# A change to a kernel

A Trainium2 kernel in raw Bass. Each change is traced through the code before it is run; then its result is given, and at the end why.

## The inputs

From the reference program:

~~~python
kernel_name = 'mk_macaron_d2_jaxref_r8_a1f1e8'
~~~

The reference program's inputs, by name, type and shape:

~~~text
L0_attn_x: float32 [4, 1024, 128]
L0_attn_Wq: float32 [128, 128]
L0_attn_Wk: float32 [128, 128]
L0_attn_Wv: float32 [128, 128]
L0_attn_Wo: float32 [128, 128]
L0_ffn_Wr: float32 [128, 4]
L0_ffn_br: float32 [4]
L0_ffn_We1: float32 [4, 128, 512]
L0_ffn_be1: float32 [4, 512]
L0_ffn_We2: float32 [4, 512, 128]
L0_ffn_be2: float32 [4, 128]
L1_attn_Wq: float32 [128, 128]
L1_attn_bq: float32 [128]
L1_attn_Wk: float32 [128, 128]
L1_attn_bk: float32 [128]
L1_attn_Wv: float32 [128, 128]
L1_attn_bv: float32 [128]
L1_attn_Wo: float32 [128, 128]
L1_attn_bo: float32 [128]
L1_attn_beta: float32 [16]
L1_attn_t: float32 [16]
L1_attn_ln_w: float32 [128]
L1_attn_ln_b: float32 [128]
L1_ffn_w_gate: float32 [128, 8]
L1_ffn_w_g: float32 [8, 128, 176]
L1_ffn_w_u: float32 [8, 128, 176]
L1_ffn_w_d: float32 [8, 176, 128]
~~~

## The kernel

This version passes the check below. Parts that the changes do not touch are left out, as marked.

~~~python
from contextlib import ExitStack
import numpy as np
import concourse.bass as bass
from concourse import mybir
F32 = mybir.dt.float32
BF16 = mybir.dt.bfloat16
I32 = mybir.dt.int32
ALU = mybir.AluOpType
ACT = mybir.ActivationFunctionType
AX = mybir.AxisListType
P = 128
B, T, D = 4, 1024, 128
H, DH = 16, 8
TOK = B * T
NT = TOK // P
TT = T // P
HEADS = B * H
CH = 512
# ... lines 19 to 27 left out
RING = 4
SIGN_OFF = 0x7FFFFFFF
class Chain:
    def __init__(self, eng, sem, base=0):
        self.eng, self.sem, self.n = eng, sem, base
# ... lines 33 to 36 left out
class Mem:
    def __init__(self, nc, ctx, tag):
        self.nc, self.ctx, self.tag, self.sems = nc, ctx, tag, []
    def sb(self, name, shape, dt=F32):
        return self.ctx.enter_context(self.nc.sbuf_tensor(f"{self.tag}_{name}", shape, dt))
    def ps(self, name, shape, dt=F32):
        return self.ctx.enter_context(self.nc.psum_tensor(f"{self.tag}_{name}", shape, dt))
    def sem(self, name):
        self.sems.append(self.ctx.enter_context(self.nc.semaphore(f"{self.tag}_{name}")))
        return self.sems[-1]
    def clear_sems(self):
# ... lines 48 to 50 left out
        with self.nc.Block() as block:
            @block.gpsimd
            def _(pool):
                for a, b in zip(starts, ends):
                    self.nc.gpsimd.sem_clear(range(a, b))
def ln_transposed(nc, tag, X, XNT, ident, add_to_x=False):
    with ExitStack() as ctx:
# ... lines 58 to 65 left out
        pt = m.ps("pt", [P, 2, CH])
        stats_done, mv_done, ve_ready, lnv, rs_ready = (m.sem(x) for x in ("stats", "mvs", "ve", "lnv", "rsr"))
        dve_chain, xn_ready, turned, evacuated = (m.sem(x) for x in ("chain", "xnr", "turned", "evac"))
        x_added = m.sem("xadd")
        with nc.Block() as block:
            @block.vector
            def _(dve):
# ... lines 73 to 95 left out
            if add_to_x:
                @block.gpsimd
                def _(pool):
# ... lines 99 to 106 left out
            def _(act):
# ... lines 108 to 118 left out
            def _(pe):
                with pe.Fori(0, NT // 8) as i:
                    for g in range(2):
                        pe.wait_ge(xn_ready, 8 * i + 4 * g + 4)
                        pe.wait_ge(evacuated, 2 * i)
                        for q in range(4):
                            last = nc.tensor.transpose(pt[:, g, q * P:(q + 1) * P], xn[:, g, q, :], ident[:])
# ... lines 126 to 133 left out
def ffn0(nc, tag, X, XNT, ident, rank, w):
    with ExitStack() as ctx:
# ... lines 136 to 143 left out
        top = m.sb("top", [P, NT])
# ... lines 145 to 151 left out
        loaded, routed, chain, mask_ready = (m.sem(x) for x in ("loaded", "routed", "chain", "mask"))
        h_done, relu_done, y_done, added = (m.sem(x) for x in ("h", "relu", "y", "added"))
        with nc.Block() as block:
            @block.sync
            def _(sp):
# ... lines 157 to 163 left out
            def _(pe):
                pe.wait_ge(loaded, 96)
                for k in range(NT):
                    last = nc.tensor.matmul(psr[:, k, :], XNT[:, k * P:(k + 1) * P], wr[:], start=True, stop=True)
# ... lines 168 to 174 left out
                def output(c, e):
                    s = E0 * c + e
                    pe.wait_ge(relu_done, FT0 * s + FT0)
                    if e >= 2:
                        pe.wait_ge(added, 4 * (s - 1))
                    elif not isinstance(c, int):
                        pe.wait_ge(added, 4 * (s - 1))
                    for q in range(4):
                        for j in range(FT0):
                            last = nc.tensor.matmul(psy[:, e % 2, q, :], hid[:, e % 2, j, q * P:(q + 1) * P],
                                                    w2[:, e * FT0 + j, :], start=(j == 0), stop=(j == FT0 - 1))
                    last.then_inc(y_done, 1)
# ... lines 187 to 196 left out
            def _(act):
# ... lines 198 to 213 left out
            def _(dve):
# ... lines 215 to 237 left out
def ffn1(nc, tag, X, XNT, ident, rank, w):
    with ExitStack() as ctx:
# ... lines 240 to 247 left out
        top = m.sb("top", [P, NT])
# ... lines 249 to 257 left out
        identb = m.sb("identb", [P, P], BF16)
# ... lines 259 to 265 left out
        loaded, ident_ready, routed, chain, e2 = (m.sem(x) for x in ("loaded", "identb", "routed", "chain", "e2"))
# ... lines 267 to 269 left out
        with nc.Block() as block:
            @block.sync
            def _(sp):
# ... lines 273 to 278 left out
            def _(pool):
                nc.gpsimd.memset(gate3[:], 0.0).then_inc(cleared, 1)
            @block.tensor
            def _(pe):
                pe.wait_ge(loaded, 80)
                pr_out = psg[:, 0, 0:NT * E1].rearrange("p (k e) -> p k e", e=E1)
                for k in range(NT):
                    last = nc.tensor.matmul(pr_out[:, k, :], XNT[:, k * P:(k + 1) * P], wgate[:],
# ... lines 287 to 290 left out
                for c in range(NCH):
# ... lines 292 to 294 left out
                    for q in range(4):
                        last = nc.tensor.transpose(out[0:96, q * P:(q + 1) * P], gate3[:, 4 * c + q, :], identb[:])
# ... lines 297 to 313 left out
                def output(c, first):
                    pe.wait_ge(hid_done, KT1 * c + KT1)
                    if not first:
                        pe.wait_ge(added, 4 * c)
                    for q in range(4):
                        for k in range(KT1):
                            last = nc.tensor.matmul(psy[:, 0, q, :], hid[:, k, q * P:(q + 1) * P], wd[:, k, :],
                                                    start=(k == 0), stop=(k == KT1 - 1))
                    last.then_inc(y_done, 1)
# ... lines 323 to 328 left out
            def _(act):
# ... lines 330 to 347 left out
            def _(dve):
                nc.vector.tensor_copy(identb[:], ident[:]).then_inc(ident_ready, 1)
                dve.wait_ge(routed, 1)
                link = Chain(dve, chain)
                link(nc.vector.tensor_copy(score[:], psg[:, 0, 0:NT * E1].rearrange("p (k e) -> p k e", e=E1)))
                first_argmax(link, nc, one1, score, top, pref, eq, rank, E1)
                link(nc.vector.scalar_tensor_tensor(rest[:], one1[:], -3.0e38, score[:], ALU.mult, ALU.add))
                first_argmax(link, nc, one2, rest, top2, pref, eq, rank, E1)
                nc.vector.tensor_tensor(pr[:, 0, :], top2[:], top[:], ALU.subtract).then_inc(e2, 1)
# ... lines 357 to 398 left out
def project(nc, tag, XNT, V, qd, kd, w, biased, ones):
    with ExitStack() as ctx:
# ... lines 401 to 406 left out
        parts = m.sb("parts", [P, 2, SPLIT, CH], BF16)
        r1 = m.sb("r1", [P, 2, CH])
        psq = m.ps("psq", [P, 2, CH])
        psv = m.ps("psv", [P, 4, D])
        loaded, q_done, hi_done, r1_done, mid_done, lo_done = (
            m.sem(x) for x in ("loaded", "qd", "hi", "r1", "mid", "lo"))
        stored = [m.sem("stored_q"), m.sem("stored_k")]
        v_done, v_out, ones_set = m.sem("vd"), m.sem("vo"), m.sem("ones")
        loads = 6 if biased else 3
        with nc.Block() as block:
            @block.sync
            def _(sp):
# ... lines 419 to 425 left out
                with sp.Fori(0, B) as b:
                    for half in range(2):
                        for n, dst in enumerate((qd, kd)):
                            sp.wait_ge(lo_done, 4 * b + 2 * half + n + 1)
                            for s in range(SPLIT):
                                sp.dma_start(dst[s, bass.ds(b * H, H), :, half * CH:(half + 1) * CH],
# ... lines 432 to 436 left out
            def _(pe):
                pe.wait_ge(loaded, 16 * loads)
                def chunk(c, first):
                    for n, wT in enumerate((wqT, wkT)):
                        if not first:
                            pe.wait_ge(r1_done, 2 * c - 1 + n)
                        nc.tensor.matmul(psq[:, n, :], wT[:], XNT[:, bass.ds(c * CH, CH)], start=True, stop=True)\
# ... lines 444 to 447 left out
                for c in range(NCH):
                    if c:
                        pe.wait_ge(v_out, 4 * c)
                    for q in range(4):
                        last = nc.tensor.matmul(psv[:, q, :], XNT[:, (4 * c + q) * P:(4 * c + q + 1) * P], wvT[:],
                                                start=True, stop=True)
                    last.then_inc(v_done, 1)
            @block.scalar
            def _(act):
# ... lines 457 to 470 left out
            def _(dve):
# ... lines 472 to 486 left out
                for c in range(NCH):
                    dve.wait_ge(v_done, c + 1)
                    for q in range(4):
                        b, t = c // 2, (4 * c + q) % TT
# ... lines 491 to 498 left out
def project_out(nc, tag, X, F, ident, w, normed):
    with ExitStack() as ctx:
# ... lines 501 to 513 left out
        ptr = m.ps("ptr", [P, 2, CH])
        psy = m.ps("psy", [P, 2, CH])
        loaded, turned, copied, y_done, added, chain, ve_ready, lnv, st, ag, p1, p2 = (
            m.sem(x) for x in ("loaded", "turned", "copied", "yd", "added", "chain", "ve", "lnv", "st", "ag", "p1", "p2"))
        loads = 4 if normed else 1
        with nc.Block() as block:
            @block.sync
            def _(sp):
# ... lines 522 to 527 left out
            def _(pe):
                pe.wait_ge(loaded, 16 * loads)
                def turn(k):
                    if k >= 2:
                        pe.wait_ge(copied, k - 1)
                    nc.tensor.transpose(ptr[:, k % 2, 0:P], F[k], ident[:]).then_inc(turned, 1)
# ... lines 534 to 543 left out
            def _(act):
# ... lines 545 to 549 left out
                if normed:
# ... lines 551 to 553 left out
                    nc.scalar.activation(rs[:], rs[:], ACT.Exp, scale=-0.5).then_inc(lnv, 1)
            @block.vector
            def _(dve):
# ... lines 557 to 566 left out
                with dve.Fori(0, NT) as i:
                    nc.vector.bn_stats(stats[:, i, :], y[:, i, :]).then_inc(st, 1)
                dve.wait_ge(st, NT)
                for i in range(NT):
                    nc.vector.bn_aggr(mv[:, i, :], stats[:, i, :]).then_inc(ag, 1)
                dve.wait_ge(ag, NT)
                nc.vector.tensor_scalar(ve[:], mv[:, :, 1], LN_EPS, None, ALU.add).then_inc(ve_ready, 1)
                dve.wait_ge(ve_ready, 1)
                dve.wait_ge(lnv, 2)
                link = Chain(dve, chain)
                link(nc.vector.tensor_tensor(t1[:], rs[:], rs[:], ALU.mult))
                link(nc.vector.tensor_tensor(t2[:], t1[:], ve[:], ALU.mult))
                link(nc.vector.tensor_scalar(t1[:], t2[:], -0.5, 1.5, ALU.mult, ALU.add))
                link(nc.vector.tensor_tensor(t2[:], rs[:], t1[:], ALU.mult))
                with dve.Fori(0, NT) as k:
                    nc.vector.tensor_scalar(y[:, k, :], y[:, k, :], mv[:, k, 0:1], t2[:, bass.ds(k, 1)],
                                            ALU.subtract, ALU.mult).then_inc(p1, 1)
                dve.wait_ge(p1, NT)
                lwb = lw[:].unsqueeze(1).broadcast_to([P, NT, D])
                lbb = lb[:].unsqueeze(1).broadcast_to([P, NT, D])
                link(nc.vector.tensor_tensor(y[:], y[:], lwb, ALU.mult))
                link(nc.vector.tensor_tensor(X[:], X[:], lbb, ALU.add))
                link(nc.vector.tensor_tensor(X[:], X[:], y[:], ALU.add))
        m.clear_sems()
def load_stacks(eng, Q, K, qd, kd, g, sem):
    for i in range(SPLIT):
        rows = slice(i * SPLIT * DH, (i + 1) * SPLIT * DH)
        eng.dma_start(Q[rows, :], qd[:, g]).then_inc(sem, 16)
        eng.dma_start(K[rows, :], kd[i, g].unsqueeze(0).broadcast_to([SPLIT, DH, T])).then_inc(sem, 16)
STACK_DMAS = 2 * SPLIT
def clear_stacks(eng, Qs, Ks, sem):
    n = 0
    for Q in Qs:
        eng.memset(Q[64:96, :], 0.0).then_inc(sem, 1)
        eng.memset(Q[96:128, :], 0.0).then_inc(sem, 1)
        n += 2
    for K in Ks:
        eng.memset(K[64:96, :], 0.0).then_inc(sem, 1)
        eng.memset(K[96:128, :], 1.0).then_inc(sem, 1)
        n += 2
    return n
def attend_causal(nc, tag, V, F, qd, kd, ident, masks):
    SLOTS = HEADS // 2
# ... lines 610 to 616 stand in the diff
        K = [m.sb(f"K{r}", [P, T], BF16) for r in range(2 * RING)]
        mask_nm = m.sb("mask_nm", [P, P], BF16)
# ... lines 619 to 625 stand in the diff
        rows = m.sb("rows", [2 * SPLIT * TT, P], BF16)
# ... lines 627 to 633 stand in the diff
            m.sem(x) for x in ("loaded", "identb", "cleared", "vhc", "negc"))
        stack_in = [m.sem(f"stack{r}") for r in range(RING)]
# ... lines 636 to 649 stand in the diff
            with eng.Fori(1, SLOTS // UNROLL) as it:
                for j in range(UNROLL):
                    body(it, j)
            for j in range(LT + 1):
                body(SLOTS // UNROLL, j)
        with nc.Block() as block:
            @block.gpsimd
            def _(pool):
                pool.wait_ge(cleared, clear_stacks(nc.gpsimd, Q, K, cleared))
                nc.gpsimd.memset(Vh[:], 0.0).then_inc(vh_cleared, 1)
                pool.wait_ge(vh_cleared, 1)
                def body(it, j):
                    s = at(it, j, LT)
                    if s is None:
                        return
                    if not (isinstance(s, int) and s < 2):
                        pool.wait_ge(pv_done, TT * (s - 1))
                    for u in range(2):
                        nc.gpsimd.tensor_copy(Vh[:, (j - LT) % 2, u, :, 0:DH + 1], V[:, 2 * s + u, :, :])\
                            .then_inc(vh_ready, 1)
                slots(pool, body)
            @block.sync
            def _(sp):
                sp.dma_start(mask_nm[:], masks[0]).then_inc(loaded, 16)
                sp.dma_start(mask_mn[:], masks[1]).then_inc(loaded, 16)
# ... lines 675 to 681 stand in the diff
                    sp.wait_ge(rows_sb, s + 1)
                    for u in range(2):
                        n = SPLIT * TT
                        sp.dma_start(Q[2 * r + u][ONES_ROW:ONES_ROW + SPLIT, :].rearrange("s (t n) -> s t n", n=P),
                                     rows[u * n:(u + 1) * n, :])\
                            .then_inc(rows_in[r], 16)
                load(0, 0, False)
                load(1, 1, False)
                for j in range(UNROLL):
                    load(j + 2, (j + 2) % RING, j + 2 >= RING)
                    send_rows(j, j)
                with sp.Fori(1, SLOTS // UNROLL - 1) as it:
                    for j in range(UNROLL):
                        load(UNROLL * it + j + 2, (j + 2) % RING, True)
                        send_rows(UNROLL * it + j, j)
                for j in range(UNROLL):
                    s = SLOTS - UNROLL + j
                    if s + 2 < SLOTS:
                        load(s + 2, (j + 2) % RING, True)
                    send_rows(s, j)
            @block.tensor
# ... lines 703 to 764 stand in the diff
                    if not (isinstance(s, int) and s < LT + 1):
                        pe.wait_ge(f_done, 2 * (s - LT))
                    nc.tensor.transpose(ptr[:].bitcast(BF16)[:, 0:P], neg[:], identb[:]).then_inc(rows_turned, 1)
                def turn_out(s, rows_before):
                    pe.wait_ge(o_sb, s + 1)
                    if rows_before is not None:
                        pe.wait_ge(rows_sb, rows_before + 1)
                    else:
                        pe.wait_ge(rows_sb, SLOTS)
                        pe.wait_ge(f_done, 2 * s)
                    for c in range(4):
                        last = nc.tensor.transpose(ptr[:, c * P:(c + 1) * P], osb[:, c * P:(c + 1) * P], ident[:])
                    last.then_inc(o_turned, 1)
                def body(it, j):
                    sm, sr, st, so = at(it, j, 0), at(it, j, 1), at(it, j, LT), at(it, j, LT + 1)
                    if sm is not None:
                        pe.wait_ge(stack_in[j % RING], PAIR_LOADS * (it + 1))
# ... lines 782 to 811 stand in the diff
                        act.wait_ge(o_turned, s)
# ... lines 813 to 822 stand in the diff
            def _(dve):
                nc.vector.tensor_copy(identb[:], ident[:]).then_inc(identb_ready, 1)
# ... lines 825 to 846 stand in the diff
                    if n == 0:
                        dve.wait_ge(o_turned, s + 1)
                        if not (isinstance(s, int) and s < 1):
                            dve.wait_ge(f_done, 2 * s)
                        nc.vector.reciprocal(rz[:], o[:, :, :, DH]).then_inc(rz_done, 1)
                    else:
# ... lines 853 to 881 stand in the diff
    SLOTS = HEADS * TT // 2
    PER = TT // 2
    UNROLL = PER * RING
    LS, LT, LE, LP = 4, 6, 6, 7
    SC = DH ** -0.5
    EDGE = 8
    CUT = 25 * T // 32
    with ExitStack() as ctx:
        m = Mem(nc, ctx, tag)
        Q = [m.sb(f"Q{r}", [P, T], BF16) for r in range(RING)]
        K = [m.sb(f"K{r}", [P, T], BF16) for r in range(RING)]
        identb = m.sb("identb", [P, P], BF16)
        Vh = m.sb("Vh", [P, 2, TT, 32])
        parh = m.sb("parh", [P, RING, 2])
        mx = m.sb("mx", [P, 2, TT])
        rem = m.sb("rem", [P, TT])
        neg3 = m.sb("neg3", [P, SPLIT, TT], BF16)
        rows = m.sb("rows", [SPLIT * TT, P], BF16)
        pt = [m.sb(f"pt{r}", [P, 2, T]) for r in range(4)]
        sg = [m.sb(f"sg{r}", [P, 2, T]) for r in range(4)]
        shifted = m.sb("shifted", [P, 2, CUT])
        osb = m.sb("osb", [P, CH])
        rz = m.sb("rz", [P, 4, 4])
        fw = m.sb("fw", [P, 4, 4, DH])
        pm = m.ps("pm", [P, T])
        pa = m.ps("pa", [P, T])
        pb = m.ps("pb", [P, T])
        po = m.ps("po", [P, CH])
        ptr = m.ps("ptr", [P, CH])
        identb_ready, cleared, vh_cleared = (m.sem(x) for x in ("identb", "cleared", "vhc"))
        stack_in = [m.sem(f"stack{r}") for r in range(RING)]
        rows_in = [m.sem(f"rowsin{r}") for r in range(RING)]
        max_mm, max_red, parts_ready, rows_turned, rows_sb, chain = (
            m.sem(x) for x in ("maxmm", "maxred", "parts", "rturned", "rsb", "chain"))
        abs_mm, abs_done, shift_done, sq_pool, sq_dve, ln_done, sig_done = (
            m.sem(x) for x in ("absmm", "abs", "shift", "sqp", "sqd", "ln", "sig"))
        tau_mm, tau_exp, vh_ready, par_ready, pv_done, o_sb, o_turned, f_done, rz_done, weighed = (
            m.sem(x) for x in ("taumm", "tauexp", "vh", "par", "pv", "osb", "oturned", "fd", "rz", "weighed"))
        HEAD_LOADS = 16 * STACK_DMAS
        def at(it, j, lag):
            s = UNROLL * it + (j - lag)
            return None if isinstance(s, int) and not 0 <= s < SLOTS else s
        def head(it, j, lag):
            return RING * it + (j - lag) // PER
        def slots(eng, body):
            for j in range(UNROLL):
                body(0, j)
            with eng.Fori(1, SLOTS // UNROLL) as it:
                for j in range(UNROLL):
                    body(it, j)
            for j in range(LP + 2):
                body(SLOTS // UNROLL, j)
        def some(x, least=1):
            return not (isinstance(x, int) and x < least)
        with nc.Block() as block:
            @block.gpsimd
            def _(pool):
                pool.wait_ge(cleared, clear_stacks(nc.gpsimd, Q, K, cleared))
                nc.gpsimd.memset(Vh[:], 0.0).then_inc(vh_cleared, 1)
                pool.wait_ge(vh_cleared, 1)
                def body(it, j):
                    s = at(it, j, LS)
                    if s is None:
                        return
                    h = head(it, j, LS)
                    if (j - LS) % PER == 0:
                        if some(h, 2):
                            pool.wait_ge(pv_done, PER * (h - 1))
                        nc.gpsimd.tensor_copy(parh[:, ((j - LS) // PER) % RING, :], par[:, h, :])\
                            .then_inc(par_ready, 1)
                        nc.gpsimd.tensor_copy(Vh[:, ((j - LS) // PER) % 2, :, 0:DH + 1], V[:, h, :, :])\
                            .then_inc(vh_ready, 1)
# ... lines 954 to 968 left out
            def _(sp):
                sp.wait_ge(cleared, 4 * RING)
                def load(h, r, wait):
                    if wait:
                        sp.wait_ge(tau_mm, TT * (h - RING) + TT)
                    load_stacks(sp, Q[r], K[r], qd, kd, h, stack_in[r])
                def send_rows(h, r):
                    sp.wait_ge(rows_sb, h + 1)
                    sp.dma_start(Q[r][ONES_ROW:ONES_ROW + SPLIT, :].rearrange("s (t n) -> s t n", n=P),
# ... lines 978 to 993 left out
            def _(pe):
                pe.wait_ge(identb_ready, 1)
                def scores(out, lhsT, rhs, t, rows_, sem):
                    for lo in range(0, T, CH):
                        last = nc.tensor.matmul(out[:, lo:lo + CH], lhsT[0:rows_, t * P:(t + 1) * P],
                                                rhs[0:rows_, lo:lo + CH], start=True, stop=True)
                    last.then_inc(sem, 1)
                def weigh(it, j, s, i):
                    h, k, r = head(it, j, LP), (j - LP) % PER, (j - LP) % 4
                    t = 2 * k + i
                    if i == 0:
                        pe.wait_ge(tau_exp, 2 * s + 2)
                        pe.wait_ge(sig_done, s + 1)
                    if t == 0:
                        pe.wait_ge(vh_ready, h + 1)
                        if some(h):
                            pe.wait_ge(o_sb, h)
                    for q, (wts, half) in enumerate(((pt[r], 0), (pt[r], 1), (sg[r], 0), (sg[r], 1))):
                        last = nc.tensor.matmul(po[32 * q:32 * q + 32, :], Vh[:, ((j - LP) // PER) % 2, t, :],
                                                wts[:, i, half * CH:(half + 1) * CH],
                                                start=(t == 0), stop=(t == TT - 1))
                    if i:
                        last.then_inc(pv_done, 1)
                def body(it, j):
                    sm, ss, st, sp_ = at(it, j, 0), at(it, j, LS), at(it, j, LT), at(it, j, LP)
                    rm, rs, rt = (((j - lag) // PER) % RING for lag in (0, LS, LT))
                    if sm is not None and j % PER == 0:
                        pe.wait_ge(stack_in[rm], HEAD_LOADS * (it + 1))
                    if st is not None and (j - LT) % PER == 0:
                        pe.wait_ge(rows_in[rt], 16 * (it + (j - LT) // PER // RING + 1))
                    for i in range(2):
                        if sm is not None:
                            if some(2 * sm + i):
                                pe.wait_ge(max_red, 2 * sm + i)
                            scores(pm, Q[rm], K[rm], 2 * (j % PER) + i, 96, max_mm)
                        if ss is not None:
                            if some(2 * ss + i):
                                pe.wait_ge(abs_done, 2 * ss + i)
                            scores(pa, K[rs], Q[rs], 2 * ((j - LS) % PER) + i, 96, abs_mm)
                        if i and sp_ is not None:
                            weigh(it, j, sp_, 0)
                        if st is not None:
                            if some(2 * st + i):
                                pe.wait_ge(tau_exp, 2 * st + i)
                            scores(pb, K[rt], Q[rt], 2 * ((j - LT) % PER) + i, P, tau_mm)
                        if i and sp_ is not None:
                            weigh(it, j, sp_, 1)
                    if j % PER == 0 and at(it, j, 1) is not None:
                        h = head(it, j, 1)
                        pe.wait_ge(parts_ready, h + 1)
                        if some(h, 2):
                            pe.wait_ge(f_done, h - 1)
                        nc.tensor.transpose(ptr[:].bitcast(BF16)[0:SPLIT * TT, 0:P],
                                            neg3[:].rearrange("p s t -> p (s t)"), identb[:])\
                            .then_inc(rows_turned, 1)
                    if (j - LP - 1) % PER == PER - 1 and at(it, j, LP + 1) is not None:
                        h = head(it, j, LP + 1)
                        pe.wait_ge(o_sb, h + 1)
                        if isinstance(h, int) and h + 3 > HEADS:
                            pe.wait_ge(rows_sb, HEADS)
                            pe.wait_ge(f_done, h)
                        else:
                            pe.wait_ge(rows_sb, h + 2)
                        for c in range(4):
                            last = nc.tensor.transpose(ptr[:, c * P:(c + 1) * P], osb[:, c * P:(c + 1) * P],
                                                       ident[:])
                        last.then_inc(o_turned, 1)
                slots(pe, body)
            @block.scalar
            def _(act):
                nc.scalar.preload_act_table_set("natural_log_exp_and_others")
                def body(it, j):
                    st, se, so = at(it, j, LT), at(it, j, LE), at(it, j, LP + 1)
                    for i in range(2):
                        if st is not None:
                            act.wait_ge(tau_mm, 2 * st + i + 1)
                            if i == 0 and some(st, 4):
                                act.wait_ge(pv_done, st - 3)
                            nc.scalar.activation(pt[(j - LT) % 4][:, i, :], pb[:], ACT.Exp, scale=SC)\
                                .then_inc(tau_exp, 1)
                        if i == 0 and so is not None and (j - LP - 1) % PER == PER - 1:
                            h = head(it, j, LP + 1)
                            act.wait_ge(pv_done, PER * h + PER)
                            if some(h):
                                act.wait_ge(o_turned, h)
                            nc.scalar.activation(osb[:], po[:], ACT.Copy).then_inc(o_sb, 1)
                        if se is not None:
# ... lines 1081 to 1088 left out
                            else:
                                act.wait_ge(ln_done, se + 1)
                                nc.scalar.activation(buf[:], buf[:], ACT.Exp, scale=-1.0).then_inc(sig_done, 1)
                slots(act, body)
            @block.vector
            def _(dve):
                nc.vector.tensor_copy(identb[:], ident[:]).then_inc(identb_ready, 1)
                def part(it, j, n):
                    if j % PER or at(it, j, 1) is None:
                        return
                    h, top = head(it, j, 1), mx[:, ((j - 1) // PER) % 2, :]
                    if n == 0:
                        dve.wait_ge(max_red, TT * h + TT)
                        if some(h):
                            dve.wait_ge(rows_turned, h)
                        nc.vector.tensor_scalar(neg3[:, 0, :], top, -1.0, None, ALU.mult).then_inc(chain, 1)
                    else:
                        dve.wait_ge(chain, 4 * h + n)
                    if n == 1:
                        nc.vector.scalar_tensor_tensor(rem[:], top, -1.0, neg3[:, 0, :], ALU.mult, ALU.subtract)\
                            .then_inc(chain, 1)
                    if n == 2:
                        nc.vector.tensor_copy(neg3[:, 1, :], rem[:]).then_inc(chain, 1)
                    if n == 3:
                        nc.vector.tensor_tensor(rem[:], rem[:], neg3[:, 1, :], ALU.subtract).then_inc(chain, 1)
                    if n == 4:
                        nc.vector.tensor_copy(neg3[:, 2, :], rem[:]).then_inc(parts_ready, 1)
                def output(it, j, n):
                    if (j - LP - 2) % PER != PER - 1 or at(it, j, LP + 2) is None:
                        return
                    h = head(it, j, LP + 2)
                    o = ptr[:].rearrange("p (c q k) -> p c q k", c=4, q=4)
                    if n == 0:
                        dve.wait_ge(o_turned, h + 1)
                        if some(h):
                            dve.wait_ge(weighed, h)
                        nc.vector.reciprocal(rz[:], o[:, :, :, DH]).then_inc(rz_done, 1)
                    if n == 1:
                        dve.wait_ge(rz_done, h + 1)
                        if some(h):
                            dve.wait_ge(f_done, h)
                        nc.vector.tensor_tensor(fw[:], o[:, :, :, 0:DH], rz[:].unsqueeze(3).broadcast_to([P, 4, 4, DH]),
                                                ALU.mult).then_inc(weighed, 1)
                    if n == 2:
                        dve.wait_ge(weighed, h + 1)
                        nc.vector.tensor_tensor(F[:, :, h, :].rearrange("p (s c) d -> p s c d", s=2),
                                                fw[:, :, 0:2, :].rearrange("p c s d -> p s c d"),
                                                fw[:, :, 2:4, :].rearrange("p c s d -> p s c d"), ALU.add)\
                            .then_inc(f_done, 1)
                def body(it, j):
                    sm, ss = at(it, j, 0), at(it, j, LS)
                    part(it, j, 0)
                    for i in range(2):
                        if sm is not None:
                            t = 2 * (j % PER) + i
                            dve.wait_ge(max_mm, 2 * sm + i + 1)
                            nc.vector.tensor_reduce(mx[:, (j // PER) % 2, t:t + 1], pm[:], AX.X, ALU.max)\
                                .then_inc(max_red, 1)
                        part(it, j, 2 * i + 1)
                        output(it, j, 2 * i)
                        if ss is not None:
                            dve.wait_ge(abs_mm, 2 * ss + i + 1)
                            if i == 0 and some(ss, 4):
                                dve.wait_ge(pv_done, ss - 3)
                            nc.vector.tensor_scalar(sg[(j - LS) % 4][:, i, :].bitcast(I32), pa[:].bitcast(I32),
                                                    SIGN_OFF, None, ALU.bitwise_and).then_inc(abs_done, 1)
                        part(it, j, 2 * i + 2)
                        output(it, j, 2 * i + 1)
                        if i == 0 and j % PER == 1 and at(it, j, 2) is not None:
                            h, r = head(it, j, 2), ((j - 2) // PER - 1) % RING
                            dve.wait_ge(rows_turned, h + 1)
# ... lines 1160 to 1172 left out
def load_sharpness(nc, tag, par, beta, t):
    with ExitStack() as ctx:
# ... lines 1175 to 1177 left out
        loaded, chain = m.sem("loaded"), m.sem("chain")
        with nc.Block() as block:
            @block.sync
            def _(sp):
# ... lines 1182 to 1184 left out
            def _(dve):
# ... lines 1186 to 1194 left out
def program(nc, x, out, w, stop=99):
# ... lines 1196 to 1199 left out
    with ExitStack() as ctx:
        m = Mem(nc, ctx, "all")
        X = m.sb("X", [P, NT, D])
        XNT = m.sb("XNT", [P, TOK])
# ... lines 1204 to 1209 left out
        with nc.Block() as block:
            @block.sync
            def _(sp):
# ... lines 1213 to 1217 left out
        F = XNT[:].rearrange("p (t h d) -> p t h d", h=HEADS, t=TT)
        l0 = {k[3:]: v for k, v in w.items() if k.startswith("f0_")}
        a0 = {k[3:]: v for k, v in w.items() if k.startswith("a0_")}
# ... lines 1221 to 1244 left out
        with nc.Block() as block:
            @block.sync
            def _(sp):
# ... lines 1248 to 1271 left out
    for part in range(SPLIT):
# ... lines 1273 to 1288 left out
~~~

## The check

Each version is built for the chip and then run in the instruction-level simulator with its race detector on. The run must end, and the outputs must be finite and agree with the reference within bounds. A version can fail by a data race, a semaphore race, a deadlock, NaN or inf, wrong values, a read of memory that it has not written, or a refusal by the build. The simulator fills memory that was never written with NaN and refuses most reads of bytes that still belong to an earlier tile.

## Change 1, to the kernel above

~~~diff
--- before.py
+++ after.py
@@ -610,7 +610,10 @@
     UNROLL = RING
     LT = 2
     SC = DH ** -0.5
-    ORDER = [t for k in range(TT // 2) for t in (k, TT - 1 - k)]
+    MAXIMA = [(u, t, half) for u in range(2) for t in range(TT) for half in range(2) if half * CH < (t + 1) * P]
+    WEIGHTS = [(u, t, half) for t in range(TT) for u in range(2) for half in range(2) if t * P < (half + 1) * CH]
+    NP = len(MAXIMA)
+    done = [1 + max(y for y, (_, t, _) in enumerate(WEIGHTS) if t == k) for k in range(TT)]
     with ExitStack() as ctx:
         m = Mem(nc, ctx, tag)
         Q = [m.sb(f"Q{r}", [P, T], BF16) for r in range(2 * RING)]
@@ -619,7 +622,7 @@
         mask_mn = m.sb("mask_mn", [P, P], BF16)
         identb = m.sb("identb", [P, P], BF16)
         Vh = m.sb("Vh", [P, 2, 2, TT, 32])
-        mx = m.sb("mx", [P, 2, 2, TT])
+        mx = m.sb("mx", [P, 2, 2, 2, TT])
         rem = m.sb("rem", [P, 2, TT])
         neg = m.sb("neg", [P, P], BF16)
         neg3 = neg[:, 0:2 * SPLIT * TT].rearrange("p (u s t) -> p u s t", u=2, s=SPLIT)
@@ -627,7 +630,8 @@
         pt = m.sb("pt", [P, 2, 2, T])
         osb = m.sb("osb", [P, CH])
         rz = m.sb("rz", [P, 4, 4])
-        sc = m.ps("sc", [P, 3, T])
+        pm = m.ps("pm", [P, 3, CH])
+        pb = m.ps("pb", [P, 3, CH])
         po = m.ps("po", [P, CH])
         ptr = m.ps("ptr", [P, CH])
         loaded, identb_ready, cleared, vh_cleared, neg_cleared = (
@@ -636,14 +640,16 @@
         rows_in = [m.sem(f"rowsin{r}") for r in range(RING)]
         max_mm, max_red, parts_ready, rows_turned, rows_sb, chain = (
             m.sem(x) for x in ("maxmm", "maxred", "parts", "rturned", "rsb", "chain"))
-        tau_mm, tau_exp, vh_ready, pv_done, o_sb, o_turned, f_done, rz_done = (
-            m.sem(x) for x in ("taumm", "tauexp", "vh", "pv", "osb", "oturned", "fd", "rz"))
+        tau_exp = [m.sem(f"tauexp{r}") for r in range(3)]
+        tau_mm, vh_ready, pv_done, o_sb, o_turned, f_done, rz_done = (
+            m.sem(x) for x in ("taumm", "vh", "pv", "osb", "oturned", "fd", "rz"))
         PAIR_LOADS = 16 * 2 * STACK_DMAS
         def at(it, j, lag):
             s = UNROLL * it + (j - lag)
             return None if isinstance(s, int) and not 0 <= s < SLOTS else s
-        def buffer(j, x, weights):
-            return (32 * j + 2 * x + weights) % 3
+        def wait_from(eng, sem, value):
+            if not (isinstance(value, int) and value <= 0):
+                eng.wait_ge(sem, value)
         def slots(eng, body):
             for j in range(UNROLL):
                 body(0, j)
@@ -675,7 +681,7 @@
                 sp.wait_ge(cleared, 8 * RING)
                 def load(s, r, wait):
                     if wait:
-                        sp.wait_ge(tau_mm, 16 * (s - RING) + 16)
+                        sp.wait_ge(tau_mm, NP * (s - RING) + NP)
                     for u in range(2):
                         load_stacks(sp, Q[2 * r + u], K[2 * r + u], qd, kd, 2 * s + u, stack_in[r])
                 def send_rows(s, r):
@@ -703,62 +709,46 @@
             def _(pe):
                 pe.wait_ge(loaded, 32)
                 pe.wait_ge(identb_ready, 1)
-                def scores_max(it, j, x):
-                    s, st = at(it, j, 0), at(it, j, LT)
-                    t, u = ORDER[x // 2], x % 2
-                    r, w, out = 2 * (j % RING) + u, (t + 1) * P, sc[:, buffer(j, x, 0), :]
-                    if st is None or isinstance(st, int) and st == 0:
-                        need = 16 * s + (x - 2 if x or j else 0)
-                        if need > 0:
-                            pe.wait_ge(max_red, need)
-                        if st is not None and x >= 2:
-                            pe.wait_ge(tau_exp, x - 1)
-                    elif x == 0 and j == 0:
-                        pe.wait_ge(max_red, 16 * s)
-                    else:
-                        pe.wait_ge(tau_exp, 16 * st + x - (2 if x == 1 and j == 0 else 1))
-                    for lo in range(0, w, CH):
-                        hi = min(lo + CH, w)
-                        nc.tensor.matmul(out[:, lo:hi], Q[r][0:96, t * P:(t + 1) * P], K[r][0:96, lo:hi],
-                                         start=True, stop=(hi < w))
-                    nc.tensor.matmul(out[:, w - P:w], identb[:], mask_nm[:], start=False, stop=True)\
-                        .then_inc(max_mm, 1)
-                def scores_tau(it, j, x):
-                    s, sm = at(it, j, LT), at(it, j, 0)
-                    t, u = ORDER[x // 2], x % 2
-                    r, lo, out = 2 * ((j - LT) % RING) + u, t * P, sc[:, buffer(j, x, 1), :]
-                    if sm is None:
-                        pe.wait_ge(max_red, 16 * SLOTS)
-                        pe.wait_ge(tau_exp, 16 * s + x - (2 if x or j else 0))
-                    elif x or j:
-                        pe.wait_ge(max_red, 16 * sm + x)
-                    else:
-                        pe.wait_ge(tau_exp, 16 * s)
-                    for a in range(lo // CH * CH, T, CH):
-                        a0 = max(a, lo)
-                        last = nc.tensor.matmul(out[:, a0:a + CH], K[r][:, t * P:(t + 1) * P], Q[r][:, a0:a + CH],
-                                                start=True, stop=(a > lo))
-                        if a <= lo:
-                            last = nc.tensor.matmul(out[:, lo:lo + P], identb[:], mask_mn[:], start=False, stop=True)
+                def scores_max(s, j, y):
+                    u, t, half = MAXIMA[y]
+                    r, lo, hi = 2 * (j % RING) + u, half * CH, min((half + 1) * CH, (t + 1) * P)
+                    diagonal = hi == (t + 1) * P
+                    wait_from(pe, max_red, NP * s + y - 2)
+                    out = pm[:, y % 3, :]
+                    last = nc.tensor.matmul(out[:, 0:hi - lo], Q[r][0:96, t * P:(t + 1) * P], K[r][0:96, lo:hi],
+                                            start=True, stop=not diagonal)
+                    if diagonal:
+                        last = nc.tensor.matmul(out[:, hi - lo - P:hi - lo], identb[:], mask_nm[:],
+                                                start=False, stop=True)
+                    last.then_inc(max_mm, 1)
+                def scores_tau(s, j, y):
+                    u, t, half = WEIGHTS[y]
+                    r, lo, hi = 2 * (j % RING) + u, max(half * CH, t * P), (half + 1) * CH
+                    diagonal = lo == t * P
+                    wait_from(pe, tau_exp[y % 3], NP // 3 * s + y // 3)
+                    out = pb[:, y % 3, :]
+                    last = nc.tensor.matmul(out[:, lo % CH:CH], K[r][:, t * P:(t + 1) * P], Q[r][:, lo:hi],
+                                            start=True, stop=not diagonal)
+                    if diagonal:
+                        last = nc.tensor.matmul(out[:, lo % CH:lo % CH + P], identb[:], mask_mn[:],
+                                                start=False, stop=True)
                     last.then_inc(tau_mm, 1)
-                def weigh(s, j, k):
-                    t = ORDER[k]
-                    pe.wait_ge(tau_exp, 16 * s + 2 * k + 2)
-                    if k == 0:
+                def weigh(s, j, t):
+                    final = done[t] - 1
+                    pe.wait_ge(tau_exp[final % 3], NP // 3 * s + final // 3 + 1)
+                    if t == 0:
                         pe.wait_ge(vh_ready, 2 * s + 2)
                         if not (isinstance(s, int) and s < 1):
                             pe.wait_ge(o_sb, s)
                     for u in range(2):
-                        for odd in range(2):
-                            c0 = (t + 1 - odd) // 2
-                            if c0 == TT // 2:
+                        for half in range(2):
+                            lo, hi = max(half * CH, t * P), (half + 1) * CH
+                            if lo >= hi:
                                 continue
-                            q = 2 * u + odd
-                            wts = pt[:, u, k % 2, :].rearrange("p (c h n) -> p c h n", h=2, n=P)[:, c0:, odd, :]
-                            final = [o for o in ORDER if (o + 1 - odd) // 2 < TT // 2][-1]
-                            last = nc.tensor.matmul(po[32 * q:32 * q + 32, c0 * P:CH].rearrange("p (c n) -> p c n", n=P),
-                                                    Vh[:, j % 2, u, t, :], wts,
-                                                    start=(k == 0), stop=(t == final))
+                            q = 2 * u + half
+                            last = nc.tensor.matmul(po[32 * q:32 * q + 32, lo - half * CH:CH],
+                                                    Vh[:, j % 2, u, t, :], pt[:, u, t % 2, lo:hi],
+                                                    start=(t == 0), stop=(lo + P == hi))
                     last.then_inc(pv_done, 1)
                 def turn_rows(s):
                     pe.wait_ge(parts_ready, s + 1)
@@ -782,30 +772,29 @@
                     if st is not None:
                         jt = j - LT
                         pe.wait_ge(rows_in[jt % RING], 32 * (it + jt // RING + 1))
-                    for x in range(16):
+                    for y in range(NP):
                         if sm is not None:
-                            scores_max(it, j, x)
-                        if x == 6 and sr is not None:
+                            scores_max(sm, j, y)
+                        if y == 9 and sr is not None:
                             turn_rows(sr)
                         if st is not None:
-                            scores_tau(it, j, x)
-                            if x % 2 and x >= 3:
-                                weigh(st, j - LT, x // 2 - 1)
-                        if x == 10 and so is not None:
+                            scores_tau(st, j - LT, y)
+                            if y - 2 in done:
+                                weigh(st, j - LT, done.index(y - 2))
+                        if y == 15 and so is not None:
                             turn_out(so, sr)
                     if st is not None:
                         weigh(st, j - LT, TT - 1)
                 slots(pe, body)
             @block.scalar
             def _(act):
-                def exp_tau(s, j, x):
-                    k, u = divmod(x, 2)
-                    t = ORDER[k]
-                    act.wait_ge(tau_mm, 16 * s + x + 1)
-                    if k >= 2 or not (isinstance(s, int) and s < 1):
-                        act.wait_ge(pv_done, TT * s + k - 1)
-                    nc.scalar.activation(pt[:, u, k % 2, t * P:T], sc[:, buffer(j, x, 1), t * P:T], ACT.Exp, scale=SC)\
-                        .then_inc(tau_exp, 1)
+                def exp_tau(s, y):
+                    u, t, half = WEIGHTS[y]
+                    lo, hi = max(half * CH, t * P), (half + 1) * CH
+                    act.wait_ge(tau_mm, NP * s + y + 1)
+                    wait_from(act, pv_done, TT * s + t - 1)
+                    nc.scalar.activation(pt[:, u, t % 2, lo:hi], pb[:, y % 3, lo % CH:CH], ACT.Exp, scale=SC)\
+                        .then_inc(tau_exp[y % 3], 1)
                 def copy_out(s):
                     act.wait_ge(pv_done, TT * s + TT)
                     if not (isinstance(s, int) and s < 1):
@@ -813,10 +802,10 @@
                     nc.scalar.activation(osb[:], po[:], ACT.Copy).then_inc(o_sb, 1)
                 def body(it, j):
                     st, so = at(it, j, LT), at(it, j, LT + 1)
-                    for x in range(16):
+                    for y in range(NP):
                         if st is not None:
-                            exp_tau(st, j, x)
-                        if x == 0 and so is not None:
+                            exp_tau(st, y)
+                        if y == 0 and so is not None:
                             copy_out(so)
                 slots(act, body)
             @block.vector
@@ -825,22 +814,24 @@
                 nc.vector.memset(neg[:], 0.0).then_inc(neg_cleared, 1)
                 dve.wait_ge(neg_cleared, 1)
                 def part(s, j, n):
-                    top = mx[:, (j - 1) % 2]
+                    far, top = mx[:, (j - 1) % 2, 1], mx[:, (j - 1) % 2, 0]
                     if n == 0:
-                        dve.wait_ge(max_red, 16 * s + 16)
-                        if not (isinstance(s, int) and s < 1):
-                            dve.wait_ge(rows_turned, s)
+                        dve.wait_ge(max_red, NP * s + NP)
+                        nc.vector.tensor_tensor(top[:, :, TT // 2:], top[:, :, TT // 2:], far[:, :, TT // 2:], ALU.max)\
+                            .then_inc(chain, 1)
+                    else:
+                        dve.wait_ge(chain, 5 * s + n)
+                    if n == 1:
+                        wait_from(dve, rows_turned, s)
                         nc.vector.tensor_scalar(neg3[:, :, 0, :], top, -1.0, None, ALU.mult).then_inc(chain, 1)
-                    else:
-                        dve.wait_ge(chain, 4 * s + n)
-                    if n == 1:
+                    if n == 2:
                         nc.vector.scalar_tensor_tensor(rem[:], top, -1.0, neg3[:, :, 0, :], ALU.mult, ALU.subtract)\
                             .then_inc(chain, 1)
-                    if n == 2:
+                    if n == 3:
                         nc.vector.tensor_copy(neg3[:, :, 1, :], rem[:]).then_inc(chain, 1)
-                    if n == 3:
+                    if n == 4:
                         nc.vector.tensor_tensor(rem[:], rem[:], neg3[:, :, 1, :], ALU.subtract).then_inc(chain, 1)
-                    if n == 4:
+                    if n == 5:
                         nc.vector.tensor_copy(neg3[:, :, 2, :], rem[:]).then_inc(parts_ready, 1)
                 def output(s, n):
                     o = ptr[:].rearrange("p (c q k) -> p c q k", c=4, q=4)
@@ -853,29 +844,30 @@
                         u = n - 1
                         dve.wait_ge(rz_done, s + 1)
                         nc.vector.tensor_tensor(
-                            F[:, :, 2 * s + u, :].rearrange("p (c h) d -> p c h d", h=2),
+                            F[:, :, 2 * s + u, :].rearrange("p (h c) d -> p c h d", h=2),
                             o[:, :, 2 * u:2 * u + 2, 0:DH],
                             rz[:, :, 2 * u:2 * u + 2].unsqueeze(3).broadcast_to([P, 4, 2, DH]), ALU.mult)\
                             .then_inc(f_done, 1)
                 def body(it, j):
                     sm, sr, so = at(it, j, 0), at(it, j, 1), at(it, j, LT + 1)
-                    for x in range(16):
-                        if x < 5 and sr is not None:
-                            part(sr, j, x)
+                    for y in range(NP):
+                        if y < 6 and sr is not None:
+                            part(sr, j, y)
                         if sm is not None:
-                            t, u = ORDER[x // 2], x % 2
-                            dve.wait_ge(max_mm, 16 * sm + x + 1)
-                            nc.vector.tensor_reduce(mx[:, j % 2, u, t:t + 1], sc[:, buffer(j, x, 0), 0:(t + 1) * P],
+                            u, t, half = MAXIMA[y]
+                            dve.wait_ge(max_mm, NP * sm + y + 1)
+                            nc.vector.tensor_reduce(mx[:, j % 2, half, u, t:t + 1],
+                                                    pm[:, y % 3, 0:min(CH, (t + 1) * P - half * CH)],
                                                     AX.X, ALU.max).then_inc(max_red, 1)
-                        if x == 7 and sr is not None:
+                        if y == 11 and sr is not None:
                             dve.wait_ge(rows_turned, sr + 1)
                             if not (isinstance(sr, int) and sr < 1):
                                 jr = j - 2
                                 dve.wait_ge(rows_in[jr % RING], 32 * (it + jr // RING + 1))
                             nc.vector.tensor_copy(rows[:], ptr[:].bitcast(BF16)[0:2 * SPLIT * TT, 0:P])\
                                 .then_inc(rows_sb, 1)
-                        if 11 <= x < 14 and so is not None:
-                            output(so, x - 11)
+                        if 17 <= y < 20 and so is not None:
+                            output(so, y - 17)
                 slots(dve, body)
         m.clear_sems()
 def attend_both(nc, tag, V, F, par, qd, kd, ident):
~~~

### Trace

1. The diff, hunk by hunk.
- Constants: `ORDER` goes; `MAXIMA`, `WEIGHTS`, `NP` and `done` arrive.
- SBUF: `mx` gains a half axis, becoming `[P, 2, 2, 2, TT]`.
- PSUM: `sc [P, 3, T]` becomes `pm [P, 3, CH]` and `pb [P, 3, CH]`.
- Semaphores: `tau_exp` becomes three; `buffer` is replaced by `wait_from`.
- SP: `load` waits on `tau_mm` in units of `NP`.
- PE: `scores_max`, `scores_tau` and `weigh` are rewritten, with a new body loop over `y`.
- ACT: `exp_tau` is rewritten per half.
- DVE: `part` gains a stage (chain stride 5), `F` is viewed as `(h c)`, and the body runs over `y`.

2. Lists by hand, with TT = 8, P = 128, CH = 512.
`MAXIMA` per u: half 0 for t = 0..7, half 1 for t = 4..7, which is 12; `NP` = 24.
`WEIGHTS`: `t * P < (half + 1) * CH` admits half 0 only for t < 4. So t = 0..3 have four entries each (indices 0..15), then t = 4: 16, 17; t = 5: 18, 19; t = 6: 20, 21; t = 7: 22, 23. Total 24, equal to `NP`, so one count serves both streams.
`done` = [4, 8, 12, 16, 18, 20, 22, 24].

3. PSUM. `pm` has three 2 KiB banks, `pb` three, `po` one, `ptr` one: 8 banks, exactly what exists. Each `pm[:, y % 3, :]` is a whole bank, so no score matmul crosses a bank and no two score groups share one.

4. `scores_max` reuse of `pm`. Is bank y % 3 free? Its previous user is y - 3, and 24 % 3 = 0 keeps the rotation across slots. The wait is `max_red >= NP * s + y - 2`, which includes that reduction. For s = 0, y = 3 it is 1. For s = 1, y = 0 it is 22, the reduction of y = 21 in slot 0. This closes.
Masks: t = 3 half 0 gives hi = 512 and is diagonal; t = 5 half 0 gives 512 against 768 and is not; t = 5 half 1 gives lo = 512, hi = 768, with the mask at columns 128:256. The reduction's width, `min(CH, (t + 1) * P - half * CH)`, is 256 there, as written.

5. `scores_tau` reuse of `pb`. The wait is `tau_exp[y % 3] >= 8 * s + y // 3`. Each semaphore rises 8 times per slot, and the earlier uses of that bank number exactly 8s + y // 3. For s = 0, y = 3 the value is 1, the exp of y = 0. This closes.
ACT reads `pb[:, y % 3, lo % CH:CH]`, the columns written. For t = 5, lo = 640 and lo % CH = 128.

6. `mx` and `part`. Half 1 of `mx` is unwritten for t < 4; is it read? `far[:, :, TT // 2:]` reads t = 4..7 only. All 24 reductions are awaited by `max_red >= NP * s + NP`. The chain rises in stages 0..4, five times, and stage n waits for 5s + n; stage 5 raises `parts_ready`. The counts agree. `neg3` is first overwritten at n = 1 behind `rows_turned`.

7. The PE's interleave of `weigh`. The lines are
`if y - 2 in done: weigh(st, j - LT, done.index(y - 2))` inside `for y in range(NP)`, and afterwards `weigh(st, j - LT, TT - 1)`.
Trips at which the condition holds: y = 6 (t = 0), 10 (t = 1), 14 (t = 2), 18 (t = 3), 20 (t = 4), 22 (t = 5). For t = 6, y - 2 = 22 needs y = 24, but the last y is 23. At y = 23, y - 2 = 21 is not in `done`.
After the loop only t = 7 is issued. Is t = 6 issued anywhere else? The printed body has no other call to `weigh`. So each slot issues seven weighings, t = 0..5 and 7.

8. Consequence for `pv_done`. `weigh` ends in `last.then_inc(pv_done, 1)`, so slot 0 brings it to 7. The waits still count TT = 8 per slot.
Slot 0 in ACT: `exp_tau` waits for `pv_done >= TT * s + t - 1`, which for t = 7 is 6, met after t = 0..5. Then exps 22 and 23 run, `weigh` t = 7 proceeds, and `pv_done` = 7.
Slot 1 in ACT: y = 0, t = 0 waits for 8 + 0 - 1 = 7, met. Next in the same trip, `copy_out(0)` waits for `pv_done >= TT * s + TT` = 8. It stands at 7.

9. Can another increment meet the 8? The only later one is slot 1's `weigh` t = 0 on the PE at y = 6.
Before it, `scores_tau(1, y = 4)` waits for `tau_exp[1] >= 8 + 1`, the exp of slot 1, y = 1. That exp lies behind `copy_out(0)` on ACT's queue. The PE therefore stops at y = 4.
Even past it, `weigh` with t = 0 has `pe.wait_ge(o_sb, s)`, that is `o_sb >= 1`, raised only by `copy_out(0)`. ACT waits for the PE and the PE for ACT: a closed cycle with no other incrementer. The Pool's wait, `pv_done >= TT * (s - 1)`, would starve as well.

10. Can something fail earlier, in slot 0? The last weighing waits only on exp 23 (`tau_exp[2] >= 8`), while exp 22 counts on `tau_exp[1]`. Both exps are on ScalarE, which the Trainium skill calls strict FIFO; a detector that did not take this as completion order could report a race on `pt` here. For t = 0..5 the point does not arise: at y = 6 the PE has already waited for exps 1, 2 and 3 through `scores_tau` 4, 5 and 6. So this is a possible, lesser fault.
For `pt` reuse, t overwrites t - 2 behind `pv_done >= 8s + t - 1`, which covers it in slot 0.

11. Remaining places. In `po`, q = 2u + half selects a 32-partition quadrant; t = 0 writes all 512 columns with start, and later t write suffixes, so accumulation lands on written columns. `stop` falls at t = 3 for half 0 and t = 7 for half 1, both issued. The `(h c)` view of `F` matches half h holding t = 4h + c. Operands are legal: PE reads SBUF, ACT and DVE read PSUM.

12. Weighing. The missing t = 6 weighing is certain on every schedule and stops the pipeline in the second weighing slot, before any output is formed. The missing term in `po` would also give wrong values, but `copy_out` is never reached. The forecast is a deadlock between ACT at `copy_out(0)` and the PE at `scores_tau(1, 4)`.

Verdict before the run: it deadlocks (chance of passing: 2 in 100).

### Result

The version deadlocked.

~~~text
DeadlockException: Deadlock detected!
simulate(): machine quiescent with 29 timeline(s) still parked — deadlock:
  core 0 I-14010: parked on SemWait { wait: SyncWait { sync_type: semaphore, id: 165, ant_name: Some("a2_pv"), wait_mode: sem_ge_reg, wait_value: None, wait_reg: Some("Pool_tmp_1829") }, receive_overhead_ns: 8 }
  core 0 I-2000: parked on SemWait { wait: SyncWait { sync_type: semaphore, id: 158, ant_name: Some("a2_rsb"), wait_mode: sem_ge_imm, wait_value: Some(3), wait_reg: None }, receive_overhead_ns: 0 }
  core 0 I-2590: parked on SemWait { wait: SyncWait { sync_type: semaphore, id: 161, ant_name: Some("a2_tauexp1"), wait_mode: sem_ge_imm, wait_value: Some(9), wait_reg: None }, receive_overhead_ns: 29 }
  core 0 I-4008: parked on SemWait { wait: SyncWait { sync_type: semaphore, id: 165, ant_name: Some("a2_pv"), wait_mode: sem_ge_imm, wait_value: Some(8), wait_reg: None }, receive_overhead_ns: 8 }
[cut]
~~~

## Trying a fix

Steps 7 to 9 found it: I-4008, parked on `a2_pv` at 8, is `copy_out(0)`; I-2590, on `a2_tauexp1` at 9, is `scores_tau(1, 4)`. The list is cut. The repair must issue t = 6; step 10's unwaited exp 22 is mended too.

~~~diff
--- before.py
+++ after.py
@@ -736,5 +736,6 @@
                 def weigh(s, j, t):
                     final = done[t] - 1
-                    pe.wait_ge(tau_exp[final % 3], NP // 3 * s + final // 3 + 1)
+                    for y in (final - 1, final):
+                        pe.wait_ge(tau_exp[y % 3], NP // 3 * s + y // 3 + 1)
                     if t == 0:
                         pe.wait_ge(vh_ready, 2 * s + 2)
@@ -785,5 +786,6 @@
                             turn_out(so, sr)
                     if st is not None:
-                        weigh(st, j - LT, TT - 1)
+                        for t in range(TT - 2, TT):
+                            weigh(st, j - LT, t)
                 slots(pe, body)
             @block.scalar
~~~

Eight weighings per slot match every `TT` count on `pv_done`. Weighing 6 needs exps 20 and 21; exps 22 and 23 need only six weighings, so no cycle forms. The added wait adds no cycle: exp 22 precedes exp 23 on ACT. No space or semaphore is added. The remaining risk is a fault in the later slots or in the new layouts that the deadlock hid; the counts traced there close. Chance of passing: 87 in 100.

The patched version passed the check.

The pass confirms that issuing t = 6 cures the deadlock: eight increments per slot now meet every `TT * s` wait, and the missing product enters `po`. The patch gives up no part of the change. The first hunk, at t = 7, adds a wait for exp 22 through `tau_exp[1]`; the pass does not show that it was needed. The patched version was not run on a chip.

## Why change 1 failed

A wait has to be reachable from the increments that can be issued before it passes. The rule rests on the code's counts and the message: the waits multiply the slot by `TT`, so each slot must issue `TT` weighings. By the same counts a chip would hang too (not run).

Before the change the loop issued k = 0 to 6, the last of them at x = 15, its final trip, and `weigh(st, j - LT, TT - 1)` issued the eighth. That kept the two counts equal.

The trace in hindsight. Step 7 decided it, by listing the trips of the `y - 2 in done` test; steps 8 and 9 named the two waits. Step 12's remark that `copy_out` is never reached is loose: ACT enters `copy_out(0)` and parks at its wait, so only the copy itself does not run. Step 10's doubt was not borne out: in the deadlocked run the PE had passed slot 0's `weigh` t = 7 before it parked at `scores_tau(1, 4)`, and no race was reported there. The pass does not contradict the bank count and waits of steps 3 to 6. No deciding step rested on left-out lines.

To carry over. When a software-pipelined loop issues late work at a delayed index, list the trips at which the test holds up to the last index, and compare the number of increments issued per slot with the constant that the waits multiply by.
